# A change to a kernel

A Trainium2 kernel in raw Bass. Each change is traced through the code before it is run; then its result is given, and at the end why.

## The inputs

From the reference program:

~~~python
kernel_name = 'mk_flamingo_gated_d1_seqx_r4_9b02d5'
~~~

The reference program's inputs, by name, type and shape:

~~~text
x: float32 [1, 2048, 256]
ctx_1024: float32 [1, 1601, 256]
g_xattn: float32 [1]
g_ffn: float32 [1]
L0_xattn_ln_l_w: float32 [256]
L0_xattn_ln_l_b: float32 [256]
L0_xattn_ln_c_w: float32 [256]
L0_xattn_ln_c_b: float32 [256]
L0_xattn_Wq: float32 [256, 1024]
L0_xattn_Wkv: float32 [256, 2048]
L0_xattn_Wo: float32 [1024, 256]
L0_xattn_bo: float32 [256]
L0_ffn_w_gate: float32 [768, 256]
L0_ffn_w_up: float32 [768, 256]
L0_ffn_w_down: float32 [256, 768]
~~~

## The kernel

This version passes the check below. Parts that the changes do not touch are left out, as marked.

~~~python
from contextlib import ExitStack
import concourse.bass as bass
from concourse import mybir
ALU = mybir.AluOpType
ACT = mybir.ActivationFunctionType
AX_X = mybir.AxisListType.X
F32 = mybir.dt.float32
F32R = mybir.dt.float32r
I16 = mybir.dt.int16
I32 = mybir.dt.int32
U16T = mybir.dt.uint16
P = 128
N, S, DM = 2048, 1601, 256
H, DH = 16, 64
FF = 768
QB = 32
KT = DM // P
PAIRS = H // 2
NB = 512
NBS = N // NB
NT = N // P
ST = -(-S // P)
SLAST = S - (ST - 1) * P
FULL = S // P
HALF = P // 2
KEYS = FULL * P + HALF
CTXW = KEYS + HALF + 1
# ... lines 28 to 38 stand in the diff
CLIP = 11.0
EXP_LO, EXP_HI = 1.6701700790245659e-05, 59874.14171519782
MAGIC = 12582912.0
QMAX = 32767.0
ROOT_MAGIC = 1597463007.0
# ... lines 44 to 46 left out
FT = FF // P
WBLK = FF // QB
# ... lines 49 to 55 left out
def steps_of(t):
    return FULL + (t + 1) % 2
def tiles_to(t, st=0):
    return (2 * FULL + 1) * (t // 2) + (FULL + 1) * (t % 2) + st
def sums_to(t, n=0):
    return FULL * t + n
def sums_after(t, st):
    if t % 2 == 0:
        return sums_to(t, max(st, 1)) if st < FULL else sums_to(t + 1, 2)
    return sums_to(t, 1 if st < 2 else st + 1)
def tile_at(g):
    pair, st = divmod(g, 2 * FULL + 1)
    return (2 * pair, st) if st <= FULL else (2 * pair + 1, st - FULL - 1)
class Seg:
    def __init__(self, t0):
        self.t0 = t0
    def count(self, per_segment, c):
        return per_segment * self.t0 + c
    def next(self):
        return Seg(self.t0 + 1)
# ... lines 76 to 79 left out
def first_of(p):
    return ORDER.index((p, 0))
def last_of(p):
    return ORDER.index((p, NBS - 1))
def kv_blocks(t):
    if t < SEGS - 2 * NBS:
        return [(t // NBS + 1, t % NBS)] if t else [(1, 0)]
    return {WT0 - 3: [(PAIRS - 1, 0)], WT0 - 2: [(PAIRS - 1, 1)], WT0 - 1: [(PAIRS - 1, 2), (PAIRS - 1, 3)]}.get(t, [])
def turn_of(t):
    return next((i for i, segs in enumerate(DENS) if t in segs), None)
def turn_in(t):
    return next((i for i, segs in enumerate(DENS) if segs[-1] == t - 1), None)
def rows_turned(i):
    return sum(2 * len(segs) for segs in DENS[:i])
def y_segments(t):
    early = [t - 4] if 4 <= t <= WT0 + 2 else []
    return early + ([t - 2] if t > WT0 else [])
def scaled_in(t):
    if t == WT0:
        return [t - 3, t - 2]
    return [t - 3] if 3 <= t < WT0 else []
def segment_jobs(t):
    if t == 0:
        jobs = [(0, ("k", 0, 1)), (0, ("v", 0, 1)), (0, ("cT", 2, 0)), (0, ("cT", 2, 1)),
# ... lines 104 to 107 left out
        return jobs + [(8, ("kvl",)), (FULL, ("m", 1))]
    jobs = [(0, ("el",))] if t == 2 else []
    for p, b in kv_blocks(t):
        jobs += [(0, ("k", p, b)), (0, ("v", p, b))]
    if t + 1 < SEGS:
        jobs += [(0, ("q", t + 1))]
    for s in y_segments(t):
# ... lines 115 to 122 stand in the diff
def job_table():
    order = [("cT", 0, k) for k in range(KT)] + [("lT", 0, k) for k in range(KT)]
# ... lines 125 to 131 stand in the diff
    return JOBS[key] % 2
def place_of(key, seg):
    return JOBS[key] // 2
def attention_ffn(nc, x, ctx_rows, g_xattn, g_ffn, ln_l_w, ln_l_b, ln_c_w, ln_c_b,
                  Wq, Wkv, Wo, bo, w_gate, w_up, w_down, out):
# ... lines 137 to 139 left out
    with ExitStack() as ctx:
        def sb(name, shape, dt=F32, stack=ctx):
            return stack.enter_context(nc.sbuf_tensor(name, shape, dt))
        def sem(name):
            return ctx.enter_context(nc.semaphore(name))
        xacc = sb("xacc", [P, NT, DM])
        z = sb("z", [P, NT, DM])
        ident = sb("ident", [P, P])
        ones = sb("ones", [P, P])
        gates = sb("gates", [P, 2])
# ... lines 150 to 155 stand in the diff
        fst = sb("fst", [P, 5, 32])
        with ExitStack() as early:
            wkv_even = sb("wkv_even", [P, 2 * H * DH], stack=early)
        wdT = sb("wdT", [P, 2, FT, DM], F32R)
        with ExitStack() as early:
# ... lines 161 to 163 left out
        with ExitStack() as att:
# ... lines 165 to 168 left out
            e_buf = sb("e_buf", [P, E_BUFS, 2, NB], stack=att)
            acc = sb("acc", [P, 3, 2, NB], stack=att)
            rden = sb("rden", [P, 2, NB], stack=att)
            den_row = sb("den_row", [P, NB], stack=att)
            den_spread = sb("den_spread", [P, NB // QB], stack=att)
            inv_spread = sb("inv_spread", [P, NB // QB], stack=att)
            oT = sb("oT", [P, 5, NB], stack=att)
            wq_all = sb("wq_all", [P, KT, H * DH], stack=att)
            wl = sb("wl", [P, KT, QB], stack=att)
# ... lines 178 to 180 left out
            el_spread = sb("el_spread", [P, NB // QB], stack=att)
            el_cols = sb("el_cols", [P, 2, NBS], stack=att)
# ... lines 183 to 189 left out
            e_flat = e_buf[:, :, :, :].rearrange("p a b n -> p (a b n)")
            cblocks = [e_flat[:, 4 * 2 * NB:5 * 2 * NB], acc[:, 1, :, :].rearrange("p h n -> p (h n)"),
                       acc[:, 2, :, :].rearrange("p h n -> p (h n)"), e_flat[:, 5 * 2 * NB:5 * 2 * NB + DM]]
# ... lines 193 to 214 left out
        ps_s, ps_o, ps_m = ps[:, 0:4, :], ps[:, 4:6, :], ps[:, 6:8, :]
# ... lines 216 to 219 left out
        ident_zero, ident_done = sem("ident_zero"), sem("ident_done")
        dve_chain = sem("dve_chain")
        ctx_norm, lat_norm, lat_root, lat_pool = sem("ctx_norm"), sem("lat_norm"), sem("lat_root"), sem("lat_pool")
        w_inverse, w_scaled, w_round, w_quant = sem("w_inverse"), sem("w_scaled"), sem("w_round"), sem("w_quant")
# ... lines 224 to 227 left out
        ebc_landed, el_spread_landed, den_whole, o_fixed, o_part = sem("ebc_landed"), sem("el_spread_landed"), sem("den_whole"), sem("o_fixed"), sem("o_part")
        job_ready = [sem("job_ready0"), sem("job_ready1")]
        job_taken = [sem("job_taken0"), sem("job_taken1")]
        w_high = sem("w_high")
        scores_ready, exp_done, clip_done, pv_done = sem("scores_ready"), sem("exp_done"), sem("clip_done"), sem("pv_done")
        summed = sem("summed")
        o_half, o_out = sem("o_half"), sem("o_out")
        den_landed, inv_done, inv_stored, inv_landed = sem("den_landed"), sem("inv_done"), sem("inv_stored"), sem("inv_landed")
# ... lines 236 to 246 left out
        def await_job(eng, key, seg=None):
            eng.wait_ge(job_ready[bank_of(key)], place_of(key, seg) + 1)
        def await_taken(eng, key, seg=None):
            eng.wait_ge(job_taken[bank_of(key)], place_of(key, seg) + 1)
        def await_all_taken(eng, keys, seg=None):
            for bank in range(2):
                mine = [key for key in keys if bank_of(key) == bank]
                if mine:
                    await_taken(eng, max(mine, key=JOBS.get), seg)
# ... lines 256 to 276 left out
        def _(sp):
# ... lines 278 to 290 left out
            def load_pair(p, parity):
                for n, (w, at) in enumerate(((Wq, 0), (Wkv, 0), (Wkv, H * DH))):
                    sp.dma_start(wst[:, parity, n, :, :],
                                 w[:, bass.ds(P * p + at, P)].rearrange("(k q) n -> q k n", q=P)).then_inc(w_loaded[parity], 16)
# ... lines 295 to 306 left out
            def turn_last_key_weights():
                await_taken(sp, ("kvl",))
                for n in range(4):
                    sp.dma_start(kvl_rows[n:n + 1, :], el_one[QB * n:QB * n + 1, :]).then_inc(kvl_stored, 16)
# ... lines 311 to 315 left out
            def store_last_key():
                sp.wait_ge(el_clip, 1)
                for b in range(NBS):
                    sp.dma_start(el_rows[b, :, :], el_one[QB * b:QB * b + H, :]).then_inc(el_stored, 16)
                sp.wait_ge(el_stored, 16 * NBS)
                p, b = ORDER[SEGS - 1]
                for h in range(2):
                    sp.dma_start(el_cols[:, h, :], el_rows[b, 2 * p + h, :].rearrange("(q p) -> p q", p=P),
                                 allow_slow_non_contiguous=True).then_inc(el_cols_landed, 16)
            def load_last_key(t, j):
                p, b = ORDER[t]
                sp.wait_ge(wl_mult, KT)
                for h in range(2):
                    sp.dma_start(ebc[DH * h:DH * h + DH, j, :],
                                 el_rows[b, 2 * p + h:2 * p + h + 1, :].to_broadcast([DH, NB])).then_inc(ebc_landed, 16)
            def load_ffn_weights():
                await_taken(sp, ("lT", NBS - 1, 1))
# ... lines 333 to 337 left out
            def turn_denominator(i):
                segs = DENS[i]
                if i:
                    sp.wait_ge(inv_done, i)
                    sp.wait_ge(o_fixed, segs[0])
                for j, t in enumerate(segs):
                    p, b = ORDER[t]
                    load_last_key(t, j)
# ... lines 346 to 351 stand in the diff
                for c in range(rows):
                    sp.dma_start(den_spread[QB * c:QB * c + QB, :],
                                 den_row[QB * c:QB * c + 1, :].rearrange("a (p e) -> a p e", p=QB)).then_inc(den_landed, 16)
                sp.wait_ge(inv_done, i + 1)
                sp.dma_start(inv_rows[0:rows, :].rearrange("c (p e) -> (c p) e", p=QB), inv_spread[0:QB * rows, :]).then_inc(inv_stored, 16)
# ... lines 357 to 361 left out
            def run(seg):
# ... lines 363 to 368 left out
                if seg.t0 % NBS == NBS - 1 and seg.t0 < SEGS - 2 * NBS:
                    p = (seg.t0 + 5) // NBS
                    await_taken(sp, ("q", seg.t0), seg)
                    sp.wait_ge(wo_scaled, p - 1)
                    load_pair(p, p % 2)
                if turn_in(seg.t0) is not None:
                    turn_denominator(turn_in(seg.t0))
# ... lines 376 to 383 left out
        def _(pool):
            pool.memset(ident[:, :], 0.0).then_inc(ident_zero, 1)
            pool.wait_ge(ident_zero, 1)
            pool.affine_select(out=ident[:, :], in_=ident[:, :], compare_op=ALU.not_equal, fill=1.0, base=0,
                               pattern=[[-1, P]], channel_multiplier=1).then_inc(ident_done, 1)
# ... lines 389 to 393 left out
            for t in range(4, NT):
                n = lat_at(t)
                pool.tensor_scalar(z[:, t, :], xacc[:, t, :], lnt[:, 1, n:n + 1], lnt[:, 3, n:n + 1],
                                   ALU.mult, ALU.add).then_inc(lat_pool, 1)
            pool.wait_ge(lat_norm, 4)
            pool.wait_ge(lat_pool, NT - 4)
            def run(seg):
                t0 = seg.t0
                p, b = ORDER[t0]
                if b == 0:
                    pool.wait_ge(w_loaded[p % 2], (p // 2 + 1) * 64)
                    if p >= 2:
                        await_job(pool, ("y", last_of(p - 2), 1), seg)
# ... lines 407 to 418 left out
        def _(act):
            act.wait_ge(in_small, 16 * 7)
            nc.scalar.activation(tg[:, :], gates[:, :], ACT.Tanh).then_inc(tanh_done, 1)
            def take_T(key, dst, n, w):
                k = key[2]
                await_job(act, key)
                nc.scalar.activation(dst[:, k, key[1] * NB:key[1] * NB + w], ps_m[:, bank_of(key), 0:w], ACT.Identity,
                                     bias=cols[:, n + 1, k:k + 1], scale=cols[:, n, k:k + 1]).then_inc(job_taken[bank_of(key)], 1)
            def q_take(seg, t):
                key = ("q", t)
                await_job(act, key, seg)
                nc.scalar.copy(qb[:, t % 2, :], ps_m[:, bank_of(key), :]).then_inc(job_taken[bank_of(key)], 1)
            def k_take(seg, p, b):
                key, w = ("k", p, b), cols_of(b)
                await_job(act, key, seg)
                nc.scalar.copy(kb[p % 2][:, b * NB:b * NB + w], ps_m[:, bank_of(key), 0:w]).then_inc(job_taken[bank_of(key)], 1)
            def v_take(seg, p, b):
                key = ("v", p, b)
                await_job(act, key, seg)
                if b < SB - 1:
                    nc.scalar.copy(vb[:, p % 2, 4 * b:4 * b + 4, :],
                                   ps_m[:, bank_of(key), :].rearrange("p (t n) -> p t n", n=P)).then_inc(job_taken[bank_of(key)], 1)
                else:
                    nc.scalar.copy(vb[:, p % 2, FULL, :], ps_m[:, bank_of(key), 0:P]).then_inc(job_taken[bank_of(key)], 1)
# ... lines 443 to 453 left out
            def w_take(m, j):
                key = ("wT", m, j)
                await_job(act, key)
                nc.scalar.copy(w_at(m, 0, j), ps_m[:, bank_of(key), :]).then_inc(w_high, 1)
            def den_take(seg, i):
                key = ("den", DENS[i][0])
                await_job(act, key, seg)
# ... lines 461 to 466 stand in the diff
                                     bias=lnt[:, 3, n:n + 1], scale=lnt[:, 1, n:n + 1]).then_inc(h_norm, 1)
            def half_out(seg, t):
                act.wait_ge(pv_done, tiles_to(t + 1))
                if t >= 5:
                    await_job(act, ("y", t - 5, 1), seg)
                nc.scalar.copy(oT[:, t % 5, :], ps_o[:, 0, :]).then_inc(o_half, 1)
            def shared_out(t):
                key = ("m", t)
                await_job(act, key)
                if t >= 5:
                    await_job(act, ("y", t - 5, 1))
                nc.scalar.copy(oT[:, t % 5, :], ps_m[:, bank_of(key), :]).then_inc(job_taken[bank_of(key)], 1)
            def kvl_take():
                key = ("kvl",)
                await_job(act, key)
                nc.scalar.copy(el_one[:, :], ps_m[:, bank_of(key), :]).then_inc(job_taken[bank_of(key)], 1)
            def el_take():
                key = ("el",)
                await_job(act, key)
                act.wait_ge(kvl_stored, 64)
                nc.scalar.activation(el_one[:, :], ps_m[:, bank_of(key), :], ACT.Exp,
                                     scale=float(DH) ** -0.5).then_inc(job_taken[bank_of(key)], 1)
            def run(seg):
                t0 = seg.t0
                for st in range(steps_of(t0)):
                    g = tiles_to(t0, st)
                    act.wait_ge(scores_ready, g + 1)
                    if g >= E_BUFS:
                        act.wait_ge(pv_done, g + 1 - E_BUFS)
                        act.wait_ge(summed, sums_after(*tile_at(g - E_BUFS)))
                    nc.scalar.activation(e_buf[:, g % E_BUFS, :, :], sc[:, g % 2, :, :], ACT.Exp,
# ... lines 498 to 520 left out
                    if st == 2:
                        if t0 == 2:
                            el_take()
                        for p, b in kv_blocks(t0):
                            k_take(seg, p, b)
                            v_take(seg, p, b)
                        if t0 + 1 < SEGS:
# ... lines 528 to 540 stand in the diff
                            h_normalise(n)
            segments(act, run)
            act.wait_ge(h_root, 3)
            for n in range(NT - NBS, NT - NBS + 2):
                h_normalise(n)
            nc.scalar.activation(warm[:, :], ones[:, 0:1], ACT.Sigmoid)
            act.wait_ge(scale_done, 1)
            for j in range(KT * NBS):
# ... lines 549 to 553 left out
                nc.scalar.copy(hT[:, 0, k, b * NB:(b + 1) * NB], h_piece(j)).then_inc(h_high, 1)
            half = FT * NBS
            def f1_take(c):
                m, f, b = f1_place(c)
                act.wait_ge(f1_ready, c + 1)
                nc.scalar.copy((gt, up)[m][:, f, b * NB:(b + 1) * NB], ps[:, c % 7, :]).then_inc(f1_out, 1)
# ... lines 560 to 580 left out
            for m in range(2):
                act.wait_ge(oi_done, m + 1)
                nc.scalar.copy(ohl[:, 0, 0, :, P * m:P * m + P], oi[:, 0, :, P * m:P * m + P]).then_inc(o_high, 1)
            for g in range(1, GROUPS):
# ... lines 585 to 587 left out
                nc.scalar.copy(ohl[:, g % 2, 0, :, :], oi[:, g % 2, :, :]).then_inc(o_high, 1)
        @block.vector
        def _(dve):
            chain = [0]
            def link(ins):
                chain[0] += 1
                ins.then_inc(dve_chain, 1)
                dve.wait_ge(dve_chain, chain[0])
            def moments(at, src, ready=None):
                for n, a in enumerate(src):
                    if ready and n in ready:
                        dve.wait_ge(ready[n], 16)
# ... lines 600 to 615 left out
            def normalise(at, src, dst, done):
                for n, (a, b) in enumerate(zip(src, dst)):
                    r = a.shape[0]
                    dve.tensor_scalar(b, a, mv[0:r, at + n, 0:1], lnt[0:r, 1, at + n:at + n + 1],
                                      ALU.subtract, ALU.mult).then_inc(done, 1)
            def top(dst, src):
                return dve.tensor_reduce(dst, src, AX_X, ALU.max, apply_absolute_value=True)
            def root_step(first, end, k):
                dve.wait_ge(dve_chain, chain[0])
                a, y, u, m = (lnt[:, j, first:end] for j in range(4))
                if k == 0:
                    ins = dve.tensor_scalar(a, mv[:, first:end, 1], 1.0, EPS, ALU.mult, ALU.add)
                elif k == 1:
                    ins = dve.tensor_scalar(y.bitcast(I32), a.bitcast(I32), 1, None, ALU.logical_shift_right)
                elif k == 2:
                    ins = dve.tensor_scalar(y.bitcast(I32), y.bitcast(I32), -1.0, ROOT_MAGIC, ALU.mult, ALU.add)
                elif k == 3 + 3 * NEWTON:
# ... lines 633 to 635 left out
                elif k % 3 == 0:
                    ins = dve.tensor_tensor(u, y, y, ALU.mult)
                elif k % 3 == 1:
                    ins = dve.scalar_tensor_tensor(out=u, in0=u, scalar=-0.5, in1=a, op0=ALU.mult, op1=ALU.mult)
                else:
                    ins = dve.scalar_tensor_tensor(out=y, in0=u, scalar=1.5, in1=y, op0=ALU.add, op1=ALU.mult)
# ... lines 642 to 649 left out
            def norm_piece(t0, st, place):
                if (t0, st, place) in ((SEGS - 3, 4, 1), (SEGS - 2, 4, 1), (SEGS - 1, 3, 1)):
                    b = t0 - (SEGS - 3)
                    for half in range(2):
                        await_taken(dve, ("y", t0 - 2, half))
                    moments(LN3 + 4 * b, rows_of_block(b))
                k = 2 * (st - 5) + place
                if t0 == SEGS - 2 and 0 <= k <= 3 + 3 * NEWTON:
                    root_step(LN3, LN3 + 2 * NBS, k)
                k += 2
                if t0 == SEGS - 1 and 0 <= k <= 3 + 3 * NEWTON:
                    root_step(LN3 + 2 * NBS, LN3 + 3 * NBS, k)
                if t0 == SEGS - 1 and place == 1 and st in (1, 2):
# ... lines 663 to 668 stand in the diff
            twice = (1.0 + EPS, EPS * EPS)
            moments(ctx_at(0), crows[0:4] + lrows[0:4], {0: in_ctx[0], 4: in_x[0]})
            inverse_root((ctx_at(0), lat_at(0), 1.0, EPS), (lat_at(0), ctx_at(4), *twice))
            normalise(ctx_at(0), crows[0:4], crows[0:4], ctx_norm)
            normalise(lat_at(0), lrows[0:4], [z[:, t, :] for t in range(4)], lat_norm)
# ... lines 674 to 676 left out
            def first_norms(st):
                if st == 0:
                    normalise(ctx_at(12), crows[12:], crows[12:], ctx_norm)
                    moments(lat_at(4), lrows[4:8], {0: in_x[1]})
                if st == 1:
                    moments(lat_at(8), lrows[8:], {0: in_x[2], 4: in_x[3]})
# ... lines 683 to 710 stand in the diff
                else:
# ... lines 712 to 717 stand in the diff
                dve.wait_ge(summed, sums_to(t, 1 if t % 2 else FULL - 1))
                dve.wait_ge(clip_done, tiles_to(even, FULL + 1))
                a = acc[rows, t % 3, :, :]
                dve.tensor_tensor(a, a, e_buf[rows, tiles_to(even, FULL) % E_BUFS, :, :], ALU.add).then_inc(summed, 1)
            def w_last_key(k):
# ... lines 723 to 725 left out
            def w_last_key_sum(k):
                dve.wait_ge(wl_mult, k + 1)
                dve.tensor_reduce(wl[:, k, 0:H], wq_all[:, k, :].rearrange("p (h d) -> p h d", d=DH), AX_X, ALU.add).then_inc(wl_done, 1)
            def clip_last_key():
                await_taken(dve, ("el",))
                dve.tensor_scalar(el_one[:, :], el_one[:, :], EXP_LO, EXP_HI, ALU.max, ALU.min).then_inc(el_clip, 1)
            def add_bias(b):
                dve.wait_ge(bias_scaled, 1)
                dve.wait_ge(lat_pool, NT - 4)
                rows = xacc[:, 4 * b:4 * b + 4, :]
                dve.tensor_tensor(rows, rows, bo_t[:, :].unsqueeze(1).to_broadcast([P, 4, DM]), ALU.add).then_inc(bias_added, 1)
            def invert_spread(i):
                dve.wait_ge(den_landed, 16 * rows_turned(i + 1))
                dve.wait_ge(el_spread_landed, 8 * rows_turned(i + 1))
                rows = 2 * QB * len(DENS[i])
                dve.tensor_tensor(den_spread[0:rows, :], den_spread[0:rows, :], el_spread[0:rows, :], ALU.add).then_inc(den_whole, 1)
                dve.wait_ge(den_whole, i + 1)
                dve.reciprocal(inv_spread[0:rows, :], den_spread[0:rows, :]).then_inc(inv_done, 1)
            def add_last_key(t, j):
                p = ORDER[t][0]
                dve.wait_ge(vl_landed, 16)
                dve.wait_ge(ebc_landed, 32 * (t + 1))
                dve.wait_ge(o_out, t + 1) if t < SEGS - 1 else await_taken(dve, ("m", t))
                dve.scalar_tensor_tensor(out=oT[:, t % 5, :], in0=ebc[:, j, :], scalar=vl[:, p:p + 1], in1=oT[:, t % 5, :],
                                         op0=ALU.mult, op1=ALU.add).then_inc(o_fixed, 1)
            def scale_out(seg, t):
                i = turn_of(t)
                dve.wait_ge(inv_landed, 16 * rows_turned(i + 1))
                dve.wait_ge(o_fixed, t + 1)
                dve.tensor_tensor(oT[:, t % 5, :], oT[:, t % 5, :], rden[:, DENS[i].index(t), :], ALU.mult).then_inc(norm_done, 1)
            def join_part(t):
                if t == SEGS - 1:
                    dve.wait_ge(o_fixed, SEGS)
                else:
                    await_taken(dve, ("m", t))
                dve.wait_ge(pv_done, tiles_to(t + 1))
                dve.tensor_tensor(oT[:, t % 5, :], ps_o[:, 0, :], oT[:, t % 5, :], ALU.add).then_inc(o_part, 1)
            def join_out(t):
# ... lines 764 to 767 left out
                dve.tensor_tensor(oT[:, t % 5, :], ps_o[:, 1, :], oT[:, t % 5, :], ALU.add).then_inc(o_out, 1)
            def add_y(seg, t, half):
                key = ("y", t, half)
                n0 = 4 * ORDER[t][1] + 2 * half
                await_job(dve, key, seg)
# ... lines 773 to 775 left out
                dve.tensor_tensor(dst, ps_m[:, bank_of(key), :].rearrange("p (t d) -> p t d", d=DM), dst,
                                  ALU.add).then_inc(job_taken[bank_of(key)], 1)
            def run(seg):
                t0 = seg.t0
                for st in range(steps_of(t0)):
                    g = tiles_to(t0, st)
                    if st == 1 and t0 >= 2 and t0 % 2 == 0:
                        join_part(t0 - 1)
                    dve.wait_ge(exp_done, g + 1)
# ... lines 785 to 791 stand in the diff
                    elif st == 0 and t0:
                        add_e(Seg(t0 - 1), FULL - 1)
                    elif st == 1 and t0:
                        join_out(t0 - 1)
                    if t0 == 0:
                        first_norms(st)
                    if t0 == 0 and 8 <= st < 8 + NBS:
                        add_bias(st - 8)
                    if st == 6 and turn_in(t0) is not None:
                        invert_spread(turn_in(t0))
                    if st == (2 if kv_blocks(t0) else 1):
# ... lines 803 to 813 stand in the diff
                            w_last_key(k)
                        for k in range(KT):
# ... lines 816 to 841 stand in the diff
            for half in range(2):
                dst = xacc[:, n + 2 * half:n + 2 * half + 2, :]
                dve.wait_ge(y_last_ready, half + 1)
                dve.tensor_tensor(dst, ps_s[:, half, :].rearrange("p (t d) -> p t d", d=DM), dst, ALU.add).then_inc(y_last_taken, 1)
            h_tops(NBS - 2)
# ... lines 847 to 854 stand in the diff
            for half in range(2):
                dve.wait_ge(heads_ready, half + 1)
                for h in range(2):
                    for q in (2 * half, 2 * half + 1):
                        dve.wait_ge(y_last_taken, (2 if h == 0 else 2 + 4 * half + q % 2 + 1))
                        dve.scalar_tensor_tensor(out=xacc[:, n + q, :], in0=ps[:, 2 + 2 * h + half, DM * (q % 2):DM * (q % 2) + DM],
                                                 scalar=inv_last[:, h, q:q + 1], in1=xacc[:, n + q, :],
                                                 op0=ALU.mult, op1=ALU.add).then_inc(y_last_taken, 1)
            dve.wait_ge(y_last_taken, 2 + 2 * NBS)
            moments(at, [xacc[:, t, :] for t in range(n, NT)])
            for k in range(4 + 3 * NEWTON):
                root_step(at, at + NBS, k)
            normalise(at + 2, [xacc[:, n + 2, :], xacc[:, n + 3, :]], [z[:, n + 2, :], z[:, n + 3, :]], h_norm)
            h_tops(NBS - 1)
            def scale_of(n, w, pieces, turn):
# ... lines 870 to 873 left out
                link(top(most, ps[:, 7, 0:P * w].rearrange("p (w q) -> p w q", q=P)))
                link(dve.scalar_tensor_tensor(out=raw, in0=most, scalar=1.0 / QMAX, in1=real, op0=ALU.mult, op1=ALU.mult))
                link(dve.tensor_scalar(scale, raw, 1e-12, None, ALU.max))
                link(dve.reciprocal(inverse, scale))
# ... lines 878 to 882 left out
            link(dve.tensor_scalar(pre[:, 1:3], pre[:, 1:3], fsc[:, 0, 1:2], None, ALU.mult))
# ... lines 884 to 939 left out
            def result(g):
                dve.wait_ge(f2_ready, g + 1)
                dve.scalar_tensor_tensor(out=z[:, 2 * g:2 * g + 2, :], in0=ps[:, g % 4, :].rearrange("p (t d) -> p t d", d=DM),
                                         scalar=fsc[:, 4, 3:4], in1=xacc[:, 2 * g:2 * g + 2, :],
                                         op0=ALU.mult, op1=ALU.add).then_inc(f2_out, 1)
            def last_result(m):
                g = GROUPS - 1
                dve.wait_ge(f2_ready, g + 1 + m)
                dve.scalar_tensor_tensor(out=z[:, 2 * g + m, :], in0=ps[:, (g + m) % 4, 0:DM], scalar=fsc[:, 4, 3:4],
                                         in1=xacc[:, 2 * g + m, :], op0=ALU.mult, op1=ALU.add).then_inc(f2_out, 1)
# ... lines 950 to 961 left out
        def _(pe):
            def bank_free(key, seg=None):
                n = place_of(key, seg)
                if JOBS[key] >= 2:
                    pe.wait_ge(job_taken[bank_of(key)], n)
                return ps_m[:, bank_of(key), :]
            def transposes(key, tiles, apart=P):
                bank = bank_free(key)
                for i, (r, src) in enumerate(tiles):
                    ins = pe.transpose(bank[:, apart * i:apart * i + r], src, ident[0:r, 0:r])
                ins.then_inc(job_ready[bank_of(key)], 1)
            def q_job(seg, t, at):
                bank = bank_free(("q", t), seg)
                pe.wait_ge(w_loaded[at[0]], at[1])
# ... lines 976 to 978 left out
                for k in range(KT):
                    ins = pe.matmul(bank, wst[:, at[0], 0, k, :], latT[:, k, b * NB:(b + 1) * NB], start=(k == 0), stop=(k == KT - 1))
                ins.then_inc(job_ready[bank_of(("q", t))], 1)
            def k_job(seg, p, b, at):
                key, w = ("k", p, b), cols_of(b)
                bank = bank_free(key, seg)
                pe.wait_ge(w_loaded[at[0]], at[1])
                if p == 0:
                    await_all_taken(pe, [("cT", b, k) for k in range(KT)])
                for k in range(KT):
                    ins = pe.matmul(bank[:, 0:w], wst[:, at[0], 1, k, :], ctxT[:, k, b * NB:b * NB + w], start=(k == 0), stop=(k == KT - 1))
                ins.then_inc(job_ready[bank_of(key)], 1)
            def v_job(seg, p, b, at):
                key = ("v", p, b)
                bank = bank_free(key, seg)
                for i, st in enumerate(range(4 * b, min(4 * b + 4, ST))):
                    for k in range(KT):
                        ins = pe.matmul(bank[:, P * i:P * i + P], ctxT[:, k, P * st:P * st + P], wst[:, at[0], 2, k, :],
                                        start=(k == 0), stop=(k == KT - 1))
                ins.then_inc(job_ready[bank_of(key)], 1)
            def den_job(seg, segs):
                bank = bank_free(("den", segs[0]), seg)
                pe.wait_ge(summed, sums_to(segs[-1] + 1))
                for j, t in enumerate(segs):
                    for h in range(2):
# ... lines 1004 to 1016 stand in the diff
                key = ("y", t, half)
                bank = bank_free(key, seg)
                s = Seg(t)
                pe.wait_ge(norm_done, s.count(1, 1))
                p = ORDER[t][0]
                pe.wait_ge(wo_scaled, p + 1)
                for m in range(2):
                    n0 = P * (2 * half + m)
                    ins = pe.matmul(bank[:, DM * m:DM * m + DM], oT[:, t % 5, n0:n0 + P], wo_g[:, p % 2, :], start=True, stop=True)
                ins.then_inc(job_ready[bank_of(key)], 1)
            def y_last(t, half):
                pe.wait_ge(norm_done, SEGS - 1)
                pe.wait_ge(exp_done, tiles_to(SEGS))
# ... lines 1030 to 1034 left out
            def y_heads(t, half):
                pe.wait_ge(o_out, SEGS)
                for m in range(2):
                    n0 = P * (2 * half + m)
                    for h in range(2):
                        rows = slice(DH * h, DH * h + DH)
                        ins = pe.matmul(ps[:, 2 + 2 * h + half, DM * m:DM * m + DM], oT[rows, t % 5, n0:n0 + P],
                                        wo_g[rows, ORDER[t][0] % 2, :], start=True, stop=True)
# ... lines 1043 to 1046 left out
            def kvl_job():
                key = ("kvl",)
                bank = bank_free(key)
                pe.wait_ge(in_wkv, 16 * KT)
                for k in range(KT):
                    for n in range(4):
                        ins = pe.matmul(bank[QB * n:QB * n + QB, :], ctxT[:, k, CTXW - 1:CTXW].to_broadcast([P, QB]),
                                        wkv_all[k][:, NB * n:NB * n + NB], start=(k == 0), stop=(k == KT - 1))
                ins.then_inc(job_ready[bank_of(key)], 1)
            def el_job():
                key = ("el",)
                bank = bank_free(key)
                pe.wait_ge(wl_done, KT)
                await_all_taken(pe, [("lT", b, k) for b in range(NBS) for k in range(KT)])
                for k in range(KT):
                    for b in range(NBS):
                        ins = pe.matmul(bank[QB * b:QB * b + QB, :], wl[:, k, :], latT[:, k, b * NB:(b + 1) * NB],
                                        start=(k == 0), stop=(k == KT - 1))
                ins.then_inc(job_ready[bank_of(key)], 1)
            def scores(seg, st):
# ... lines 1067 to 1071 left out
                if t0 == 0 and st % 4 == 0:
                    await_taken(pe, ("k", 0, st // 4))
# ... lines 1074 to 1077 left out
                for half in range(2):
                    t = t0 + half if st == FULL else t0
                    key0 = P * st if st == FULL else P * st + HALF * half
                    for h in range(2):
                        rows = slice(DH * h, DH * h + DH)
# ... lines 1083 to 1085 left out
            def values(seg, st):
                t0 = seg.t0
                g, (p, b) = tiles_to(t0, st), ORDER[t0]
                if st % 4 == 0 and b == 0:
                    await_taken(pe, ("v", p, st // 4), seg)
# ... lines 1091 to 1093 left out
                for half in range(2):
                    rows = slice(HALF * half, HALF * half + HALF)
                    for h in range(2):
                        ins = pe.matmul(ps_o[DH * h:DH * h + DH, half, :], vb[rows, p % 2, st, DH * h:DH * h + DH],
                                        e_buf[rows, g % E_BUFS, h, :], start=(st == 0),
                                        stop=(st == FULL - 1 and (half == 1 or t0 % 2 == 1)))
                ins.then_inc(pv_done, 1)
            def shared_values(t):
                g, key = tiles_to(t, FULL), ("m", t + 1)
                bank = bank_free(key)
                pairs = [ORDER[t][0], ORDER[t + 1][0]]
                await_taken(pe, ("v", pairs[1], SB - 1))
                pe.wait_ge(clip_done, g + 1)
                rows = slice(HALF, P)
                for h in range(2):
                    ins = pe.matmul(bank[DH * h:DH * h + DH, :], vb[rows, pairs[1] % 2, FULL, DH * h:DH * h + DH],
                                    e_buf[rows, g % E_BUFS, h, :], start=True, stop=True)
                ins.then_inc(job_ready[bank_of(key)], 1)
                rows = slice(0, HALF)
                for h in range(2):
                    ins = pe.matmul(ps_o[DH * h:DH * h + DH, 0, :], vb[rows, pairs[0] % 2, FULL, DH * h:DH * h + DH],
                                    e_buf[rows, g % E_BUFS, h, :], start=False, stop=True)
                ins.then_inc(pv_done, 1)
            pe.wait_ge(ident_done, 1)
# ... lines 1118 to 1135 left out
            q_job(None, 0, loaded(0, None))
            v_job(None, 0, 0, loaded(0, None))
            scores(Seg(0), 0)
            scores(Seg(0), 1)
            for k in range(KT):
# ... lines 1141 to 1147 stand in the diff
                        k, f = n // FT, n % FT
                        at = DM * (FT * m + f) + P * k
                        tiles.append((P, zf[:, at:at + P]))
                    else:
                        f, d = n // KT, n % KT
                        tiles.append((P, wpiece[4 + d][:, P * f:P * f + P]))
                transposes(key, tiles)
            def run(seg):
                t0 = seg.t0
                steps = steps_of(t0)
                for st in range(steps):
                    if st + 2 < steps:
                        scores(seg, st + 2)
                    elif t0 + 1 < SEGS:
                        scores(seg.next(), st + 2 - steps)
                    if st == FULL:
                        shared_values(t0)
                        continue
                    for key in [k for at, k in segment_jobs(t0) if at == st]:
                        kind = key[0]
                        if kind == "den":
                            den_job(seg, DENS[turn_in(t0)])
                        elif kind == "q":
                            q_job(seg, t0 + 1, loaded(ORDER[t0 + 1][0], seg))
                        elif kind == "k":
                            k_job(seg, key[1], key[2], loaded(key[1], seg))
                        elif kind == "v":
                            v_job(seg, key[1], key[2], loaded(key[1], seg))
                        elif kind == "y":
                            y_job(seg, key[1], key[2])
                        elif kind == "cT":
                            ctx_transpose(key[1], key[2])
                        elif kind == "lT":
                            lat_transpose(key[1], key[2])
                        elif kind == "kvl":
                            kvl_job()
                        elif kind == "el":
                            el_job()
# ... lines 1186 to 1191 stand in the diff
                for _ in range(n):
                    pe.matmul(ps[:, bank, NB - P:NB], ident[:, :], ident[:, :], start=True, stop=True)
            y_last(SEGS - 2, 0)
            y_last(SEGS - 2, 1)
            den_last()
            y_heads(SEGS - 1, 0)
            y_heads(SEGS - 1, 1)
            pe.wait_ge(y_last_taken, 2)
            keep_clock(0, 11)
            def spread_max(n, w, turn):
# ... lines 1202 to 1204 left out
                for j in range(w):
                    ins = pe.matmul(ps[:, 7, P * j:P * j + P], fsc[:, n + j, 0:1].to_broadcast([P, P]), ident[:, :],
# ... lines 1207 to 1213 left out
            for j in range(KT * NBS):
# ... lines 1215 to 1222 left out
                for i in range(4):
                    ins = pe.transpose(ps[:, j, P * i:P * i + P], z[:, 4 * b + i, P * k:P * k + P], ident[:, :])
# ... lines 1225 to 1254 left out
            for g in range(GROUPS):
                bank = [ps[:, g % 4, DM * m:DM * m + DM] for m in range(2)]
# ... lines 1257 to 1295 left out
~~~

## The check

Each version is built for the chip and then run in the instruction-level simulator with its race detector on. The run must end, and the outputs must be finite and agree with the reference within bounds. A version can fail by a data race, a semaphore race, a deadlock, NaN or inf, wrong values, a read of memory that it has not written, or a refusal by the build. The simulator fills memory that was never written with NaN and refuses most reads of bytes that still belong to an earlier tile.

## Change 1, to the kernel above

~~~diff
--- before.py
+++ after.py
@@ -28,11 +28,17 @@
 SB = -(-S // NB)
 LN3 = ST + NT
 SEGS = PAIRS * NBS
-WQ0 = SEGS // 2 - 2
+PREP0 = 7
+PREP = (4, 5, 0, 1, 2, 3)
 ORDER = [(t // NBS, t % NBS) for t in range(SEGS - 2 * NBS)]
 ORDER += [(PAIRS - 2, b) for b in range(NBS - 1)] + [(PAIRS - 1, b) for b in range(NBS - 1)]
 ORDER += [(PAIRS - 2, NBS - 1), (PAIRS - 1, NBS - 1)]
 WT0 = ORDER.index((PAIRS - 1, 0))
+TURNED = (2, 0, 1)
+WT_AT = {14: [(2, 0)], 15: [(2, 1)], 16: [(2, 2)],
+         WT0: [(0, 0), (0, 1)], WT0 + 1: [(0, 2), (1, 0)], WT0 + 2: [(1, 1), (1, 2)]}
+WT_ORDER = [key for t in sorted(WT_AT) for key in WT_AT[t]]
+ROWS_AT = FULL - 4
 DENS = [(t, t + 1) for t in range(0, WT0 - 1, 2)] + [(t,) for t in range(WT0 - 1, SEGS - 1)]
 E_BUFS = 6
 EPS = 1e-5
@@ -115,8 +121,7 @@
         jobs += [(0, ("y", s, 0)), (0, ("y", s, 1))]
     if turn_in(t) is not None:
         jobs += [(0, ("den", DENS[turn_in(t)][0]))]
-    if WT0 <= t < WT0 + 3:
-        jobs += [(0, ("wT", t - WT0, j)) for j in range(3)]
+    jobs += [(0, ("wT", m, j)) for m, j in WT_AT.get(t, [])]
     if t % 2 == 0:
         jobs += [(FULL, ("m", t + 1))]
     return jobs
@@ -125,7 +130,7 @@
     order += [("k", 0, 0), ("q", 0), ("v", 0, 0)] + [("cT", 1, k) for k in range(KT)]
     for t in range(SEGS):
         order += [key for _, key in segment_jobs(t)]
-    order += [("den", SEGS - 1)]
+    order += [("rows",), ("den", SEGS - 1)]
     return {key: n for n, key in enumerate(order)}
 JOBS = job_table()
 def bank_of(key):
@@ -150,6 +155,7 @@
         tg = sb("tg", [P, 2])
         cols = sb("cols", [P, 4, KT])
         bo_t = sb("bo_t", [P, DM])
+        pick = sb("pick", [P, 2])
         stats = sb("stats", [P, LN3 + NT, 6])
         mv = sb("mv", [P, LN3 + NT, 2])
         lnt = sb("lnt", [P, 4, LN3 + NT])
@@ -346,6 +352,7 @@
                     sp.dma_start(el_spread[2 * QB * j:2 * QB * j + 2 * QB, :],
                                  el_rows[b, 2 * p:2 * p + 2, :].rearrange("c (p e) -> (c p) e", p=QB)).then_inc(el_spread_landed, 16)
                 if segs[-1] == SEGS - 2:
+                    sp.wait_ge(ebc_landed, 32 * (SEGS - 1))
                     load_last_key(SEGS - 1, 1)
                 await_taken(sp, ("den", segs[0]))
                 rows = 2 * len(segs)
@@ -461,6 +468,10 @@
                 if i:
                     act.wait_ge(den_landed, 16 * rows_turned(i))
                 nc.scalar.copy(den_row[:, :], ps_m[:, bank_of(key), :]).then_inc(job_taken[bank_of(key)], 1)
+            def rows_take():
+                await_job(act, ("rows",))
+                act.wait_ge(den_landed, 16 * rows_turned(len(DENS)))
+                nc.scalar.copy(den_row[:, :], ps_m[:, bank_of(("rows",)), :]).then_inc(job_taken[bank_of(("rows",))], 1)
             def h_normalise(t):
                 n = LN3 + t
                 nc.scalar.activation(z[:, t, :], xacc[:, t, :], ACT.Identity,
@@ -528,13 +539,14 @@
                             q_take(seg, t0 + 1)
                         if turn_in(t0) is not None:
                             den_take(seg, turn_in(t0))
-                        if WT0 <= t0 < WT0 + 3:
-                            for j in range(3):
-                                w_take(t0 - WT0, j)
+                        for m, j in WT_AT.get(t0, []):
+                            w_take(m, j)
                     if t0 == SEGS - 1 and st == 0:
                         act.wait_ge(h_root, 1)
                         for n in range(2 * NBS):
                             h_normalise(n)
+                    if t0 == SEGS - 1 and st == ROWS_AT + 3:
+                        rows_take()
                     if t0 == SEGS - 1 and st == steps_of(t0) - 1:
                         act.wait_ge(h_root, 2)
                         for n in range(2 * NBS, 3 * NBS):
@@ -663,6 +675,8 @@
                     h_tops(st - 1)
             link(dve.memset(ones[:, :], 1.0))
             dve.memset(wl[:, :, H:QB], 0.0)
+            dve.wait_ge(ident_done, 1)
+            link(dve.tensor_tensor(pick[:, :], ident[:, 0:2 * QB:QB], ident[:, 2 * QB:4 * QB:QB], ALU.add))
             link(dve.memset(mv[:, ctx_at(ST - 1), :], 1.0))
             crows = [cblocks[t // 4][0:rows_of(t), t % 4, :] for t in range(ST)]
             lrows = [xacc[:, t, :] for t in range(NT)]
@@ -683,28 +697,31 @@
                     inverse_root((lat_at(4), LN3, *twice))
                     dve.scalar_tensor_tensor(out=lnt[:, 3, lat_at(4):LN3], in0=mv[:, lat_at(4):LN3, 0], scalar=-1.0,
                                              in1=lnt[:, 1, lat_at(4):LN3], op0=ALU.mult, op1=ALU.mult).then_inc(lat_root, 1)
-            def w_scales(w):
+            def w_scales(n):
+                w = PREP[n]
                 blocks = wpiece[w].rearrange("p (n e) -> p n e", e=QB)
                 dve.wait_ge(in_w, 64)
                 link(top(wsc[:, w, 0, :], blocks))
                 link(dve.tensor_scalar(wsc[:, w, 1, :], wsc[:, w, 0, :], 1.0 / WMAX, 1e-12, ALU.mult, ALU.max))
                 dve.reciprocal(wsc[:, w, 2, :], wsc[:, w, 1, :]).then_inc(w_inverse, 1)
-            def w_integers(w):
-                dve.wait_ge(w_scaled, w + 1)
+            def w_integers(n):
+                w = PREP[n]
+                dve.wait_ge(w_scaled, n + 1)
                 dve.tensor_scalar(wpiece[w], wpiece[w], MAGIC, MAGIC, ALU.add, ALU.subtract).then_inc(w_round, 1)
             def w_low(m, j):
                 key = ("wT", m, j)
-                dve.wait_ge(w_high, 3 * m + j + 1)
+                dve.wait_ge(w_high, WT_ORDER.index((m, j)) + 1)
                 dve.tensor_tensor(w_at(m, 1, j), ps_m[:, bank_of(key), :], w_at(m, 0, j).bitcast(F32),
                                   ALU.subtract).then_inc(job_taken[bank_of(key)], 1)
-            def w_multiply(w, row, ready, done):
+            def w_multiply(n, row, ready, done):
+                w = PREP[n]
                 blocks = wpiece[w].rearrange("p (n e) -> p n e", e=QB)
-                dve.wait_ge(ready, w + 1)
+                dve.wait_ge(ready, n + 1)
                 dve.tensor_tensor(blocks, blocks, wsc[:, w, row, :].unsqueeze(2).to_broadcast([P, WBLK, QB]),
                                   ALU.mult).then_inc(done, 1)
             def add_e(seg, st):
                 t0 = seg.t0
-                n = 1 if st == 1 else st + t0 % 2
+                n = 1 if st == 1 else st + t0 % 2 - (2 if t0 == SEGS - 1 and st > ROWS_AT + 1 else 0)
                 a = acc[:, t0 % 3, :, :]
                 if st == 1:
                     a = e_buf[:, tiles_to(t0) % E_BUFS, :, :]
@@ -712,6 +729,8 @@
                     dve.wait_ge(summed, sums_to(t0, n - 1))
                 dve.wait_ge(clip_done, tiles_to(t0, st + 1))
                 dve.tensor_tensor(acc[:, t0 % 3, :, :], a, e_buf[:, tiles_to(t0, st) % E_BUFS, :, :], ALU.add).then_inc(summed, 1)
+            def by_rows(t, st):
+                return t == SEGS - 1 and ROWS_AT <= st < ROWS_AT + 2
             def add_shared(t):
                 even = t - t % 2
                 rows = slice(HALF * (t % 2), HALF * (t % 2) + HALF)
@@ -785,7 +804,7 @@
                     tile = e_buf[:, g % E_BUFS, :, :]
                     dve.tensor_scalar(tile, tile, EXP_LO, EXP_HI, ALU.max, ALU.min).then_inc(clip_done, 1)
                     norm_piece(t0, st, 0)
-                    if st >= 2:
+                    if st >= 2 and not by_rows(t0, st - 1):
                         add_e(seg, st - 1)
                     elif st == 0 and t0 % 2:
                         add_shared(t0 - 1)
@@ -803,11 +822,7 @@
                         for t in scaled_in(t0):
                             add_last_key(t, DENS[turn_of(t)].index(t))
                             scale_out(seg, t)
-                    if st == 10 and turn_in(t0) is not None and t0 >= WT0:
-                        add_last_key(t0 - 1, 0)
-                    if st == 10 and t0 == SEGS - 1:
-                        add_last_key(t0, 1)
-                    if st == 11 and turn_in(t0) is not None and t0 >= WT0:
+                    if st == FULL - 1 and WT0 <= t0 < SEGS - 1:
                         scale_out(seg, t0 - 1)
                     if t0 == 1 and st == 2:
                         for k in range(KT):
@@ -816,26 +831,33 @@
                             w_last_key_sum(k)
                     if t0 == 2 and st == 2:
                         clip_last_key()
-                    if st == 2 and WQ0 <= t0 < WQ0 + 12 and (t0 - WQ0) % 2 == 0:
-                        w = (t0 - WQ0) // 2
-                        w_scales(w)
-                        w_multiply(w, 2, w_inverse, w_scaled)
                     if st == (2 if kv_blocks(t0) else 1):
                         for t in y_segments(t0):
                             add_y(seg, t, 0)
                             add_y(seg, t, 1)
-                    if st == 2 and WQ0 <= t0 < WQ0 + 12 and (t0 - WQ0) % 2 == 0:
-                        w_integers(w)
-                        w_multiply(w, 1, w_round, w_quant)
-                    if st == 2 and WT0 <= t0 < WT0 + 3:
-                        for j in range(3):
-                            w_low(t0 - WT0, j)
+                    if st == 2:
+                        for m, j in WT_AT.get(t0, []):
+                            w_low(m, j)
+                    if st == 2 and PREP0 <= t0 < PREP0 + 3 * len(PREP):
+                        n, third = divmod(t0 - PREP0, 3)
+                        if third == 0:
+                            w_scales(n)
+                        elif third == 1:
+                            w_multiply(n, 2, w_inverse, w_scaled)
+                        else:
+                            w_integers(n)
+                            w_multiply(n, 1, w_round, w_quant)
+                    if st == 2 and t0 >= WT0:
+                        add_last_key(t0 - 1, 0)
+                        if t0 == SEGS - 1:
+                            add_last_key(t0, 1)
                     if st == 2 and t0 % 2:
                         add_shared(t0)
                     norm_piece(t0, st, 1)
             segments(dve, run)
             t = SEGS - 1
             add_e(Seg(t), FULL - 1)
+            scale_out(Seg(t), t - 1)
             join_part(t)
             join_out(t)
             n, at = NT - NBS, LN3 + NT - NBS
@@ -847,8 +869,9 @@
             den_bank = bank_of(("den", t))
             await_job(dve, ("den", t))
             dve.wait_ge(el_cols_landed, 32)
-            link(dve.tensor_tensor(el_cols[:, :, :].rearrange("p h q -> p (h q)"), ps_m[:, den_bank, 0:2 * NBS],
-                                   el_cols[:, :, :].rearrange("p h q -> p (h q)"), ALU.add))
+            for part in range(2):
+                link(dve.tensor_tensor(el_cols[:, :, :], ps_m[:, den_bank, 2 * NBS * part:2 * NBS * part + 2 * NBS]
+                                       .rearrange("p (q h) -> p h q", h=2), el_cols[:, :, :], ALU.add))
             dve.reciprocal(inv_last[:, :, :].rearrange("p h q -> p (h q)"),
                            el_cols[:, :, :].rearrange("p h q -> p (h q)")).then_inc(job_taken[den_bank], 1)
             await_taken(dve, ("den", t))
@@ -1004,13 +1027,24 @@
                         at = QB * (2 * j + h)
                         ins = pe.matmul(bank[at:at + QB, :], ones[:, 0:QB], acc[:, t % 3, h, :], start=True, stop=True)
                 ins.then_inc(job_ready[bank_of(("den", segs[0]))], 1)
+            def rows_job(t, st):
+                bank = bank_free(("rows",))
+                for j in range(2):
+                    for h in range(2):
+                        at = QB * (2 * j + h)
+                        ins = pe.matmul(bank[at:at + QB, :], ones[:, 0:QB], e_buf[:, tiles_to(t, st + j) % E_BUFS, h, :],
+                                        start=True, stop=True)
+                ins.then_inc(job_ready[bank_of(("rows",))], 1)
             def den_last():
                 t = SEGS - 1
                 bank = bank_free(("den", t))
-                pe.wait_ge(summed, sums_to(t + 1))
+                await_taken(pe, ("rows",))
+                for q in range(NBS):
+                    pe.matmul(bank[:, 2 * (NBS + q):2 * (NBS + q) + 2], den_row[:, P * q:P * q + P], pick[:, :], start=True, stop=True)
+                pe.wait_ge(summed, sums_to(t + 1) - 2)
                 for q in range(NBS):
                     for h in range(2):
-                        ins = pe.matmul(bank[:, NBS * h + q:NBS * h + q + 1], acc[:, t % 3, h, P * q:P * q + P], ones[:, 0:1],
+                        ins = pe.matmul(bank[:, 2 * q + h:2 * q + h + 1], acc[:, t % 3, h, P * q:P * q + P], ones[:, 0:1],
                                         start=True, stop=True)
                 ins.then_inc(job_ready[bank_of(("den", t))], 1)
             def y_job(seg, t, half):
@@ -1141,7 +1175,7 @@
                 ctx_transpose(1, k)
             def w_transposes(key):
                 _, m, j = key
-                pe.wait_ge(w_quant, 2 * m + 2)
+                pe.wait_ge(w_quant, 2 * TURNED.index(m) + 2)
                 tiles = []
                 for n in range(4 * j, 4 * j + 4):
                     if m < 2:
@@ -1186,6 +1220,8 @@
                         else:
                             w_transposes(key)
                     values(seg, st)
+                    if t0 == SEGS - 1 and st == ROWS_AT + 1:
+                        rows_job(t0, ROWS_AT)
             segments(pe, run)
             end = Seg(SEGS)
             def keep_clock(bank, n):
~~~

### Trace

1. Hunks in order.
 - Constants: PREP0, PREP, TURNED, WT_AT, WT_ORDER, ROWS_AT = 8 replace WQ0.
 - `segment_jobs`: wT jobs follow WT_AT. `job_table`: ("rows",) is inserted before ("den", 31).
 - `pick` [P, 2] is a new SBUF buffer.
 - SP: a wait on ebc_landed before the last `load_last_key`.
 - ACT: `rows_take` writes den_row; w_take follows WT_AT.
 - DVE: `pick` is built; weight preparation runs in PREP order; `add_e` count changes and `by_rows` skips two sums; add_last_key moves to st 2; the last scale_out moves after the segments; el_cols is added in two parts.
 - PE: `rows_job`, a new `den_last`, the w_quant threshold.

2. Constants. S = 1601 gives ST = 13, FULL = 12; SEGS = 32, WT0 = 27; even segments have 13 steps, odd ones 12. DENS holds 13 pairs (0,1)..(24,25), then (26,)..(30,): 18 turns, 31 segments, so rows_turned(18) = 62.

3. Does `summed` still add up in segment 31? sums_to(31) = 372. The increments are: add_e st 1 (1), add_shared (2), st 2..7 (3..8). At loop steps 9 and 10, `by_rows(t0, st - 1)` skips tiles 8 and 9, and the `elif` arms need st 0 or 1, so nothing else runs. For st = 10, n = 10+1-2 = 9, waiting for 372+8. For st = 11, n = 10. The total is 382, and `den_last` waits for `sums_to(t + 1) - 2` = 382. ACT's largest summed wait is for g = 399: tile 393 = (31, 5), so sums_to(31, 6), reached when add_e st 5 completes. Counts agree.

4. Are tiles 8 and 9 still intact and clipped when `rows_job` reads them? They are g = 396 and 397, slots 0 and 1. The next users would be 402 and 403, but the last tile is 399. `rows_job` has no clip wait of its own; it follows values(31, 8) and values(31, 9) on PE, which need the same clipped tiles. Their wait lines (1091-1093) are left out; `shared_values` prints the matching form `pe.wait_ge(clip_done, g + 1)`. No printed line shows an opening.

5. Jobs of segment 31: y(29,0) on bank a, y(29,1) on b, den(30) on a, rows on b, den(31) on a. rows waits for y(29,1), taken by DVE at st 1; den(31) waits for den(30), taken by ACT at st 2. `rows_job` fills quadrants 0, 32, 64 and 96, each 32 rows by 512 fp32, one full bank. All 128 rows are written before ACT copies them.

6. Can `rows_take` clobber den_row while SP still reads it? It waits for den_landed 16*62, which is every den_spread DMA. The last two need den(30), taken at ACT st 2, well before st 11. PE reaches `rows_job` after scores(11) were issued, so ACT at st 11 can wait for it without a cycle. Closed by `act.wait_ge(den_landed, ...)`.

7. Algebra of `den_last`. `pick` column 0 is ident column 0 + 64, column 1 is 32 + 96. Row 32*(2j+h) puts h = 0 at rows 0 and 64, h = 1 at 32 and 96, so column h sums both tiles for h. The output is column 8+2q+h; the acc part is column 2q+h. DVE reads 0:8 and 8:16 with "(q h) -> p h q" against el_cols [P, 2, 4]. Shapes match, and `link` orders the two read-modify-writes. Each instruction has one PSUM input. The Trainium skill's PSUM page says first_mm clears bits, not data, and no group accumulates across these starts.

8. Who writes `pick` before PE reads it? DVE, after `ident_done`, with a chain wait, so every later DVE semaphore that PE waits on follows it. Pool's ident work waits only on its own semaphore, so this wait closes no cycle. Growth is 8 bytes per partition before padding; both inputs start at partition 0.

9. Weight preparation: n = 0..5 runs at t0 = 7+3n, 8+3n, 9+3n, ending at 24. Semaphore waits use n, data uses w = PREP[n]; increments are in n order. Pieces 4, 5 finish at 12; 0, 1 at 18; 2, 3 at 24. `2 * TURNED.index(m) + 2` gives m=2: 2, m=0: 4, m=1: 6, needed in segments 14, 27 and 28. Data matches, since m = 2 reads wpiece[4+d] and m < 2 reads zf columns of pieces 0..3.

10. Is starting at segment 7 too early? `w_scales` waits for in_w 64, and `load_ffn_weights` waits only for a lT job among its printed lines. The SP line that calls it is left out, so its segment is not visible. Are the m = 2 destinations free at 14? `wdT` lies on the outer stack over the closed `wkv_even`, whose printed reader is kvl in segment 0. w_at is left out; by shape wdT (2 x 6 x 256) fits m = 2. m = 0 and m = 1 are written no earlier than before.

11. Job order around wT. In segments 14-16, PE issues k, v, q, y, y, den, wT; ACT takes k, v, q, den, wT in that order at st 2, and DVE does add_y then `w_low` at st 2. scores(st 2) precede the jobs on PE, so both takers can reach st 2. WT_ORDER equals ACT's w_high order. z rows under pieces 0..3 are overwritten by h_normalise only in segment 31, after transposes end at 29.

12. add_last_key at st 2: for t0 = 27, SP's turn 13 needs inv_done 13 (t0 = 26, st 6) and o_fixed 26 (st 1 here); its ebc load precedes its wait for den. DVE then waits for ebc_landed 32*27 without a cycle. Subsequent single turns repeat this one segment later. For t0 = 31, could increments of the 31 load meet the wait for 30? `sp.wait_ge(ebc_landed, 32 * (SEGS - 1))` holds the later DMA back, which meets the DMA page's warning on shared semaphores. Slot 1 was last read for segment 25, and o_fixed 30 covers it.

13. add_last_key(31, 1) waits for m(31) taken. The y(29) jobs occupy both banks and DVE has consumed both at st 1, so m(31) was taken earlier. scale_out(30) now follows the segments; its reader `y_last` waits for norm_done 31, and PE issues it after all values. join_part(31) waits for o_fixed 32, reached at st 2.

14. Later users of banks 6 and 7: den(31) moves bank, but DVE reads it and awaits its taken count before the printed tail that leads to ps[:, 7]; rows is taken before `den_last` starts.

15. Weighing: no printed line gives a fault. The riskiest new access is PE reading den_row in `den_last`, closed by `await_taken(pe, ("rows",))`; next the early last-key loads, closed by the new SP wait. The unseen issue point of the weight loads and w_at leave some doubt. The forecast is a pass.

Verdict before the run: it passes the check (chance of passing: 80 in 100).

### Result

The version passed the check. It also gave the right result on a Trainium2 chip.

## Why change 1 passed

A near version failed with a semaphore race:

~~~text
SemaphoreRace: DVE (I-5578) waits for semaphore $138 ebc_landed >= 992, which can be met by SP (I-479) (incremented it to 976), SP (I-480) (incremented it to 992) and also by SP (I-483) (incremented it to 1008), SP (I-484) (incremented it to 1024): on hardware the wait may pass after either.
~~~

From that version to this one:

~~~diff
--- before.py
+++ after.py
@@ -353,4 +353,5 @@
                                  el_rows[b, 2 * p:2 * p + 2, :].rearrange("c (p e) -> (c p) e", p=QB)).then_inc(el_spread_landed, 16)
                 if segs[-1] == SEGS - 2:
+                    sp.wait_ge(ebc_landed, 32 * (SEGS - 1))
                     load_last_key(SEGS - 1, 1)
                 await_taken(sp, ("den", segs[0]))
@@ -869,6 +870,7 @@
             await_job(dve, ("den", t))
             dve.wait_ge(el_cols_landed, 32)
-            link(dve.tensor_tensor(el_cols[:, :, :], ps_m[:, den_bank, 0:2 * NBS].rearrange("p (q h) -> p h q", h=2),
-                                   el_cols[:, :, :], ALU.add))
+            for part in range(2):
+                link(dve.tensor_tensor(el_cols[:, :, :], ps_m[:, den_bank, 2 * NBS * part:2 * NBS * part + 2 * NBS]
+                                       .rearrange("p (q h) -> p h q", h=2), el_cols[:, :, :], ALU.add))
             dve.reciprocal(inv_last[:, :, :].rearrange("p h q -> p (h q)"),
                            el_cols[:, :, :].rearrange("p h q -> p (h q)")).then_inc(job_taken[den_bank], 1)
@@ -1039,10 +1041,10 @@
                 await_taken(pe, ("rows",))
                 for q in range(NBS):
-                    pe.matmul(bank[:, 2 * q:2 * q + 2], den_row[:, P * q:P * q + P], pick[:, :], start=True, stop=False)
+                    pe.matmul(bank[:, 2 * (NBS + q):2 * (NBS + q) + 2], den_row[:, P * q:P * q + P], pick[:, :], start=True, stop=True)
                 pe.wait_ge(summed, sums_to(t + 1) - 2)
                 for q in range(NBS):
                     for h in range(2):
                         ins = pe.matmul(bank[:, 2 * q + h:2 * q + h + 1], acc[:, t % 3, h, P * q:P * q + P], ones[:, 0:1],
-                                        start=False, stop=True)
+                                        start=True, stop=True)
                 ins.then_inc(job_ready[bank_of(("den", t))], 1)
             def y_job(seg, t, half):
~~~

The easiest place to break is `ebc_landed` in the last denominator turn. `load_last_key` starts two DMAs of 16, so segment 30's pair brings the count to 976 and 992, and segment 31's pair to 1008 and 1024. For segment 30, `add_last_key` waits for 32 * (30 + 1) = 992. The near version's message names exactly these increments: I-479 and I-480, or I-483 and I-484, could meet that wait. The line `sp.wait_ge(ebc_landed, 32 * (SEGS - 1))` holds segment 31's DMAs back until 992 is whole. It depends only on DMAs SP has already issued, so it closes no cycle.

The deciding rule comes from the message and the DMA page: DMAs in flight that share a semaphore can fill each other's count.

The kernel before the change had the two loads without this wait. There `add_last_key(t0 - 1, 0)` ran at step 10, after `invert_spread` at step 6 had waited on `den_landed` from DMAs SP issued later. That likely satisfied the checker. Moving the call to step 2 puts it before `invert_spread`.

The trace in hindsight. The forecast was right. Step 12 decided it: it asked whether segment 31's increments could meet segment 30's wait and closed that with the new SP line, citing the shared-semaphore warning. The near version's message confirms that this was the real risk.

Step 11 is false where it says "In segments 14-16, PE issues k, v, q, y, y, den, wT": the pairs in `DENS` end at 13 and 15, so `turn_in(15)` is None and segment 15 has no den job.

Steps 4 and 10 rested partly on left-out lines: the clip wait in `values`, the call of `load_ffn_weights` and `w_at`. The pass shows no checked fault there; it does not show those lines.

To carry over. When a DMA consumer is moved earlier past another wait, check whether later DMAs on the same semaphore can now fill its count, and whether the issuer waits for the earlier total, or for something that follows the consumer's wait, before starting them.
